# A change to a kernel

A Trainium2 kernel in Tile for eight cores. Each change is traced through the code before it is run; then its result is given, and at the end why.

## The inputs

From the reference program:

~~~python
kernel_name = 'mk_decoder_preln_d1_seqx_r4_8a57bb'
~~~

The reference program's inputs, by name, type and shape, before any split over the cores:

~~~text
x: bfloat16 [8, 100, 512]
ctx_2048: bfloat16 [8, 361, 512]
L0_attn_w_qkv: bfloat16 [1536, 512]
L0_attn_b_qkv: bfloat16 [1536]
L0_attn_w_out: bfloat16 [512, 512]
L0_attn_b_out: bfloat16 [512]
L0_xattn_Wq: bfloat16 [512, 512]
L0_xattn_bq: bfloat16 [512]
L0_xattn_Wk: bfloat16 [512, 512]
L0_xattn_bk: bfloat16 [512]
L0_xattn_Wv: bfloat16 [512, 512]
L0_xattn_bv: bfloat16 [512]
L0_xattn_Wo: bfloat16 [512, 512]
L0_xattn_bo: bfloat16 [512]
L0_ffn_gate_w: bfloat16 [8, 512]
L0_ffn_gate_b: bfloat16 [8]
L0_ffn_W1: bfloat16 [8, 256, 512]
L0_ffn_W2: bfloat16 [8, 512, 256]
L0_ffn_W3: bfloat16 [8, 256, 512]
L0_ffn_Ws1: bfloat16 [256, 512]
L0_ffn_Ws2: bfloat16 [512, 256]
L0_ffn_Ws3: bfloat16 [256, 512]
~~~

## The kernel

This version passes the check below.

~~~python
import math
import concourse.bass as bass
import concourse.tile as tile
from concourse import mybir
from concourse.kernels.custom_comms.operand import DstId, remote_transfer
from concourse.libnrt import (
    TRN2_NUM_CORES_PER_NODE,
    PhysicalAddress,
    get_dma_mask_from_physical,
    logical_to_physical_core_id,
)
BF = mybir.dt.bfloat16
F32 = mybir.dt.float32
ALU = mybir.AluOpType
ACT = mybir.ActivationFunctionType
AX = mybir.AxisListType
ET = mybir.EngineType
T = 100
C = 361
CP = 363
D = 512
E = 8
NEG = -1.0e30
EPS = 1e-5
LIMIT = 40.0
SC = 1.0 / math.sqrt(32.0)
KC = [(0, 121), (121, 120), (241, 120)]
BAT = ("core_a", "core_b", "hbm")
def input_shard_spec():
    return {"x": (BAT, None, None), "ctx_2048": (BAT, None, None)}
def gather_to_rank0(tc, every, mine):
    n = TRN2_NUM_CORES_PER_NODE
    def phys(lg, node4):
        return logical_to_physical_core_id(lg, node4, trn_type="TRN2")
    alike = all(phys(lg, 0) == phys(lg, 1) for lg in range(n))
    with tc.collective(replica_groups=[list(range(8))], shared_outs=[every[:]], sems=1) as cc:
        sem = cc.sems[0]
        for arm in tc.SwitchCoreId([ET.Pool], n=n if alike else 4 * n):
            lg = arm.logical % n
            rank = lg % 8
            ids = [phys(lg - rank + r, arm.node_id_4) for r in range(8)]
            masks = [get_dma_mask_from_physical(p, ids[0]) for p in ids]
            pa = PhysicalAddress.from_phys(ids[0])
            cc.remote_dma_fused(
                [
                    remote_transfer(
                        dst_ids=[DstId(rid=pa.rid, pnc=pa.pnc)],
                        dma_engine_mask=masks[rank],
                        remote_sem=sem.sem,
                        src=mine[:],
                        dst=every[:, rank, :],
                    )
                ]
            )
            if rank == 0:
                cc.wait_inc(sem, sum(bin(m).count("1") for m in masks), acquire=[every[:]])
def kernel(tc, ins, outs):
    nc = tc.nc
    out = outs[0]
    ins = {k: (v[:] if len(v.shape) == 1 else v[:, :] if len(v.shape) == 2 else v[:, :, :]) for k, v in ins.items()}
    with (
        tc.sbuf_pool(name="w", bufs=1) as wp,
        tc.sbuf_pool(name="sb", bufs=1) as sb,
        tc.sbuf_pool(name="rot", bufs=2) as rot,
        tc.psum_pool(name="ps", bufs=1) as ps,
    ):
        ops = []
        def at(t, fn):
            ops.append((t, len(ops), fn))
        cnt = [0]
        def bk(shape, dt=F32):
            return pst("b", shape, dt, 6)
        def pst(tag, shape, dt=F32, bufs=1):
            cnt[0] += 1
            return ps.tile(shape, dt, name=f"{tag}{cnt[0]}", tag=tag, bufs=bufs)
        def mm(o, l, r, st, sp=False):
            nc.tensor.matmul(o, lhsT=l, rhs=r, start=st, stop=sp, skip_group_check=True)
        def rg(t, g):
            return t[32 * g : 32 * g + 32]
        def wtile(name, rows, cols):
            return wp.tile([128, cols // 128, rows], BF, name=name)
        P = {}
        with tc.manual_schedule(engines={ET.PE, ET.Activation, ET.DVE, ET.Pool, ET.SP}):
            x = sb.tile([T, D], BF, name="x")
            nc.sync.dma_start(out=x[:], in_=ins["x"][0])
            def wT(name, src, rows, cols, eng=nc.sync):
                t = wtile(name, rows, cols)
                eng.dma_start_transpose(out=t[:], in_=src)
                return t
            wk = wT("wk", ins["L0_attn_w_qkv"][512:1024, :], 512, 512)
            nc.scalar.preload_act_table_set("natural_log_exp_and_others")
            wq = wT("wq", ins["L0_attn_w_qkv"][0:512, :], 512, 512)
            ctx = sb.tile([121, 3, D], BF, name="ctx")
            wv = wT("wv", ins["L0_attn_w_qkv"][1024:1536, :], 512, 512)
            wo = wT("wo", ins["L0_attn_w_out"], 512, 512)
            xk = wT("xk", ins["L0_xattn_Wk"], 512, 512)
            xq = wT("xq", ins["L0_xattn_Wq"], 512, 512)
            xv = wT("xv", ins["L0_xattn_Wv"], 512, 512)
            xo = wT("xo", ins["L0_xattn_Wo"], 512, 512)
            ws1 = wT("ws1", ins["L0_ffn_Ws1"], 256, 512)
            ws3 = wT("ws3", ins["L0_ffn_Ws3"], 256, 512)
            ws2 = wT("ws2", ins["L0_ffn_Ws2"], 512, 256)
            w1, w3, w2 = {}, {}, {}
            order = [nc.alloc_registers(f"order{k}", engines=[ET.SP]) for k in range(E)]
            nsp = nc.alloc_registers("n_sp", engines=[ET.SP])
            def slot_load(k):
                e = bass.ds(P["order", k], 1)
                w1[k] = wT(f"w1_{k}", ins["L0_ffn_W1"][e].rearrange("a i d -> (a i) d"), 256, 512)
                w3[k] = wT(f"w3_{k}", ins["L0_ffn_W3"][e].rearrange("a i d -> (a i) d"), 256, 512)
                w2[k] = wT(f"w2_{k}", ins["L0_ffn_W2"][e].rearrange("a d i -> (a d) i"), 512, 256)
            ident = sb.tile([128, 128], BF, name="ident")
            nc.gpsimd.memset(ident[:], 1.0)
            nc.gpsimd.affine_select(
                out=ident[:], in_=ident[:], compare_op=ALU.is_equal, fill=0.0, base=0,
                pattern=[[-1, 128]], channel_multiplier=1,
            )
            ones = sb.tile([128, 128], BF, name="ones")
            nc.vector.memset(ones[:], 1.0)
            zeros = sb.tile([128, D], BF, name="zeros")
            nc.vector.memset(zeros[:], 0.0)
            B1 = sb.tile([128, D], BF, name="B1")
            nc.vector.memset(B1[:], 0.0)
            B = sb.tile([128, D], BF, name="B")
            nc.vector.memset(B[:], 0.0)
            gb = sb.tile([128, E], BF, name="gb")
            nc.gpsimd.dma_start(out=gb[:], in_=ins["L0_ffn_gate_b"].partition_broadcast(128))
            iop = sb.tile([128, 1], mybir.dt.int32, name="iop")
            nc.gpsimd.iota(iop[:], pattern=[[0, 1]], base=0, channel_multiplier=1)
            nc.gpsimd.dma_start(out=B1[0:3, :], in_=ins["L0_attn_b_qkv"].rearrange("(a n) -> a n", a=3))
            mkq = sb.tile([T, T], BF, name="mkq")
            nc.gpsimd.memset(mkq[:], 0.0)
            nc.gpsimd.affine_select(
                out=mkq[:], in_=mkq[:], compare_op=ALU.is_ge, fill=NEG, base=0,
                pattern=[[1, T]], channel_multiplier=-1,
            )
            ctxT = sb.tile([128, 4, CP], BF, name="ctxT")
            dw = sb.tile([T, 128], BF, name="dw")
            stdz = sb.tile([128, T], BF, name="stdz")
            mine = sb.tile([128, D], BF, name="mine")
            every = sb.tile([128, 8, D], BF, name="every")
            nc.gpsimd.memset(every[:], 0.0)
            gw = sb.tile([8, D], BF, name="gw")
            def ctxload(j):
                o, n = KC[j]
                nc.gpsimd.dma_start(out=ctx[0:n, j, :], in_=ins["ctx_2048"][0, o : o + n, :])
            def bload(row, nm):
                nc.gpsimd.dma_start(out=B[row : row + 1, :], in_=ins[nm].rearrange("(a n) -> a n", a=1))
            bload(3, "L0_attn_b_out")
            bload(5, "L0_xattn_bo")
            bload(32, "L0_xattn_bq")
            ctxload(0)
            nc.gpsimd.memset(ctxT[:], 0.0)
            ctxload(1)
            nc.gpsimd.memset(dw[:], 0.0)
            nc.gpsimd.memset(stdz[:], 0.0)
            nc.gpsimd.memset(mine[:], 0.0)
            ctxload(2)
            bvB = sb.tile([121, D], BF, name="bvB")
            nc.gpsimd.dma_start(out=bvB[:], in_=ins["L0_xattn_bv"].partition_broadcast(121))
            nc.gpsimd.dma_start(out=gw[:], in_=ins["L0_ffn_gate_w"])
            bm4 = sb.tile([128, 4], F32, name="bm4")
            nc.vector.tensor_reduce(
                out=bm4[:], in_=ident[:].rearrange("p (g c) -> p g c", g=4), axis=AX.X, op=ALU.add
            )
            bm = sb.tile([128, 4, T], BF, name="bm")
            nc.vector.tensor_copy(out=bm[:], in_=bm4[:].unsqueeze(2).to_broadcast([128, 4, T]))
            sel8 = sb.tile([128, 8, 128], BF, name="sel8")
            nc.vector.tensor_copy(out=sel8[:], in_=ident[:, 0:8].unsqueeze(2).to_broadcast([128, 8, 128]))
            gtop = sb.tile([128, E], F32, name="gtop")
            gidx = sb.tile([128, E], mybir.dt.uint32, name="gidx")
            gidf = sb.tile([128, E], F32, name="gidf")
            iopf = sb.tile([128, 1], F32, name="iopf")
            gcan = sb.tile([128, E], F32, name="gcan")
            gnf = sb.tile([128, 1], F32, name="gnf")
            gn = sb.tile([128, 1], mybir.dt.int32, name="gn")
            selE = sb.tile([128, E], F32, name="selE")
            selS = sb.tile([128, E, 128], BF, name="selS")
            def experts_order():
                nc.vector.max(out=gtop[:], in_=gb[:])
                nc.vector.tensor_scalar(
                    out=gcan[:], in0=gtop[:], scalar1=1.01, scalar2=gtop[:, 1:2], op0=ALU.add, op1=ALU.is_ge
                )
                nc.vector.tensor_reduce(out=gnf[:], in_=gcan[:], axis=AX.X, op=ALU.add)
                nc.vector.tensor_copy(out=gn[:], in_=gnf[:])
                nc.vector.max_index(out=gidx[:], in_max=gtop[:], in_values=gb[:])
            at(5.5, experts_order)
            def slot_sel():
                nc.gpsimd.tensor_copy(out=gidf[:], in_=gidx[:])
                nc.gpsimd.tensor_copy(out=iopf[:], in_=iop[:])
                nc.gpsimd.tensor_scalar(out=selE[:], in0=gidf[:], scalar1=iopf[:], scalar2=None, op0=ALU.is_equal)
                nc.gpsimd.tensor_copy(out=selS[:], in_=selE[:].unsqueeze(2).to_broadcast([128, E, 128]))
            at(15.0, slot_sel)
            nreg = nc.alloc_registers("n", engines=[ET.PE, ET.Activation, ET.DVE, ET.Pool, ET.SP])
            by_eng = {r.engine: r for r in nreg}
            def n_load(eng):
                nc.reg_load(by_eng[eng], gn[0:1, 0:1])
            at(5.6, lambda: n_load(ET.Activation))
            at(21.99, lambda: n_load(ET.PE))
            at(15.35, lambda: n_load(ET.DVE))
            at(15.2, lambda: n_load(ET.Pool))
            def sp_regs():
                nc.reg_load([next(iter(r)) for r in order], gidx[0:1, 0:8])
                n_load(ET.SP)
                for k in range(E):
                    P["order", k] = nc.snap(order[k], engines=[ET.SP], donate=True, min_val=0, max_val=E - 1)
                slot_load(0)
                slot_load(1)
            at(10.0, sp_regs)
            st = sb.tile([T, 6], F32, name="st")
            mv = sb.tile([T, 2], F32, name="mv")
            l1 = sb.tile([T, 1], F32, name="l1")
            rs1 = sb.tile([T, 1], F32, name="rs1")
            xn = sb.tile([T, D], BF, name="xn")
            xT = sb.tile([128, 4, T], BF, name="xT")
            def f():
                nc.vector.bn_stats(out=st[:], in_=x[:])
                nc.vector.bn_aggr(out=mv[:], in_=st[:])
                nc.scalar.activation(l1[:], mv[:, 1:2], ACT.Ln, bias=EPS)
                nc.scalar.activation(rs1[:], l1[:], ACT.Exp, scale=-0.5)
                nc.vector.tensor_scalar(
                    out=xn[:], in0=x[:], scalar1=mv[:, 0:1], scalar2=rs1[:], op0=ALU.subtract, op1=ALU.mult
                )
                for hf in range(2):
                    pt = bk([128, 2, T], BF)
                    for k in range(2):
                        kk = 2 * hf + k
                        nc.tensor.transpose(pt[:, k, :], xn[:, 128 * kk : 128 * kk + 128], ident[0:T, 0:T])
                    if hf:
                        nc.scalar.copy(xT[:, 2:4], pt[:])
                    else:
                        nc.vector.tensor_copy(out=xT[:, 0:2], in_=pt[:])
            at(2.2, f)
            def warm(n, w=400):
                if "warm" not in P:
                    P["warm"] = pst("y", [128, D])
                for _ in range(n):
                    mm(P["warm"][:, 0:w], zeros[:, 0:128], zeros[:, 0:w], True, True)
            at(0.5, lambda: warm(7))
            at(5.75, lambda: warm(2))
            at(5.95, lambda: warm(1))
            at(6.15, lambda: warm(1))
            at(6.3, lambda: warm(1))
            qz = sb.tile([128, 4, 4, T], BF, name="qz")
            kT = sb.tile([128, 4, T], BF, name="kT")
            pT = sb.tile([T, 4, 4, T], BF, name="pT")
            v = sb.tile([T, D], BF, name="v")
            def kproj():
                pk = bk([128, 4, T])
                for c in range(4):
                    for k in range(4):
                        mm(pk[:, c, :], wk[:, k, 128 * c : 128 * c + 128], xT[:, k, :], k == 0, k == 3)
                nc.scalar.copy(kT[:], pk[:])
            def qproj(c):
                pq = bk([128, T])
                for k in range(4):
                    mm(pq[:], wq[:, k, 128 * c : 128 * c + 128], xT[:, k, :], k == 0)
                mm(pq[:], B1[:, 128 * c : 128 * c + 128], sel8[:, 0, 0:T], False, True)
                nc.vector.tensor_tensor(
                    out=qz[:, c], in0=pq[:].unsqueeze(1).to_broadcast([128, 4, T]), in1=bm[:], op=ALU.mult
                )
            def sview(c):
                return P["s", c][:]
            def smask(c):
                P["s", c] = bk([T, 4, T])
                mm(sview(c), ident[0:T, 0:T], mkq[:].unsqueeze(1).to_broadcast([T, 4, T]), True)
            def sself(c):
                mm(sview(c), kT[:, c, :], qz[:, c], False, True)
                nc.scalar.activation(pT[:, c], sview(c), ACT.Exp, scale=SC)
            def vproj(i):
                if i == 0:
                    P["v"] = bk([T, D])
                if i < 4:
                    mm(P["v"][:], xT[:, i, :], wv[:, i, :], i == 0)
                else:
                    mm(P["v"][:], sel8[:, 2, 0:T], B1[:], False, True)
                    nc.vector.tensor_copy(out=v[:], in_=P["v"][:])
            for c in range(4):
                at(2.0 + 0.01 * c, lambda c=c: smask(c))
            at(4.8, kproj)
            at(5.70, lambda: qproj(0))
            at(5.80, lambda: qproj(1))
            at(5.90, lambda: qproj(2))
            at(6.00, lambda: sself(0))
            at(6.10, lambda: qproj(3))
            at(6.20, lambda: sself(1))
            at(6.40, lambda: sself(2))
            at(6.50, lambda: (vproj(0), vproj(1)))
            at(6.60, lambda: sself(3))
            at(6.70, lambda: (vproj(2), vproj(3)))
            at(6.75, lambda: vproj(4))
            def f():
                XT = P["XT"] = pst("xt", [128, 4, T])
                for o in range(4):
                    mm(XT[:, o, :], x[:, 128 * o : 128 * o + 128], ident[0:T, 0:T], o == 0)
                for o in range(4):
                    mm(XT[:, o, :], B[:, 128 * o : 128 * o + 128], sel8[:, 3, 0:T], False)
            at(9.45, f)
            aT = sb.tile([128, 4, T], BF, name="aT")
            LR = sb.tile([128, 4, 2, T], F32, name="LR")
            gx = sb.tile([128, 2, 4], F32, name="gx")
            def guard(i):
                for m, op in enumerate((ALU.max, ALU.min)):
                    nc.vector.tensor_reduce(
                        out=gx[:, m, i : i + 1], in_=LR[:, i].rearrange("p a t -> p (a t)"), axis=AX.X, op=op
                    )
            def recip(p, on_act, i):
                S = P["S", p]
                r = P["r", p] = rot.tile([128, 2, T], F32, name="r", bufs=4)
                if on_act:
                    lr = LR[:, i]
                    nc.scalar.activation(lr, S[:], ACT.Ln)
                    nc.scalar.activation(r[:], lr, ACT.Exp, scale=-1.0)
                else:
                    nc.vector.reciprocal(r[:], S[:])
            def nmul(p, dst):
                nc.vector.tensor_tensor(
                    out=dst[:, 2 * p : 2 * p + 2, :], in0=P["U", p][:], in1=P["r", p][:], op=ALU.mult
                )
            def sum1(c):
                if c % 2 == 0:
                    P["S", c // 2] = bk([128, 2, T])
                for g in range(4):
                    mm(rg(P["S", c // 2], g)[:, c % 2, :], ones[0:T, 0:32], pT[:, c, g, :], True, True)
            def pv1(c):
                if c % 2 == 0:
                    P["U", c // 2] = bk([128, 2, T])
                for g in range(4):
                    h = 4 * c + g
                    mm(rg(P["U", c // 2], g)[:, c % 2, :], v[:, 32 * h : 32 * h + 32], pT[:, c, g, :], True, True)
            def out1(c):
                for o in range(4):
                    mm(P["XT"][:, o, :], wo[:, c, 128 * o : 128 * o + 128], aT[:, c, :], False, c == 3)
            at(6.55, lambda: (sum1(0), sum1(1)))
            at(6.61, lambda: recip(0, True, 0))
            at(6.76, lambda: (sum1(2), sum1(3)))
            at(6.77, lambda: recip(1, True, 1))
            for c in range(4):
                at(10.0 + 0.1 * c, lambda c=c: pv1(c))
                if c % 2:
                    at(10.01 + 0.1 * c, lambda c=c: nmul(c // 2, aT))
                at(10.7 + 0.1 * c, lambda c=c: out1(c))
            k2 = sb.tile([128, 4, CP], BF, name="k2")
            v2 = sb.tile([121, 3, D], BF, name="v2")
            def ctxtr(j):
                o, n = KC[j]
                p = bk([128, 4, 122], BF)
                for k in range(4):
                    nc.tensor.transpose(p[:, k, 0:n], ctx[0:n, j, 128 * k : 128 * k + 128], ident[0:n, 0:n])
                if j < 2:
                    nc.vector.tensor_copy(out=ctxT[:, :, 121 * j : 121 * j + n], in_=p[:, :, 0:n])
                else:
                    nc.scalar.copy(ctxT[:, :, 121 * j : 121 * j + n], p[:, :, 0:n])
            at(9.47, lambda: ctxtr(0))
            at(10.3, lambda: ctxtr(1))
            at(10.63, lambda: ctxtr(2))
            def k2proj(c):
                p = bk([128, CP])
                for k in range(4):
                    mm(p[:], xk[:, k, 128 * c : 128 * c + 128], ctxT[:, k, :], k == 0, k == 3)
                if c in (1, 2):
                    nc.scalar.copy(k2[:, c, :], p[:])
                else:
                    nc.vector.tensor_copy(out=k2[:, c, :], in_=p[:])
            at(11.3, lambda: k2proj(0))
            at(11.6, lambda: k2proj(1))
            at(11.8, lambda: k2proj(2))
            def v2proj(j, k):
                if k == 0:
                    P["v2", j] = bk([121, D])
                p = P["v2", j]
                mm(p[:], ctxT[:, k, 121 * j : 121 * j + 121], xv[:, k, :], k == 0, k == 3)
                if k == 3:
                    nc.vector.tensor_tensor(out=v2[:, j, :], in0=p[:], in1=bvB[:], op=ALU.add)
            xb = [sb.tile([128, 4, T], BF, name=f"xb{i}") for i in range(2)]
            xcT = [sb.tile([128, 4, T], BF, name=f"xcT{i}") for i in range(2)]
            sq = [sb.tile([128, 4, T], BF, name=f"sq{i}") for i in range(2)]
            ln = [sb.tile([128, T], F32, name=f"ln{i}") for i in range(2)]
            rstd = [sb.tile([128, T], F32, name=f"rstd{i}") for i in range(2)]
            mrep = [sb.tile([128, T], BF, name=f"mrep{i}") for i in range(2)]
            onesd = sb.tile([128, 128], BF, name="onesd")
            at(1.0, lambda: nc.gpsimd.memset(onesd[:], 1.0 / D))
            msq = [sb.tile([128, T], F32, name=f"msq{i}") for i in range(2)]
            var = [sb.tile([128, T], F32, name=f"var{i}") for i in range(2)]
            def lnA(i):
                XT = P["XT"]
                mp = P["mp"] = bk([128, T])
                for hf in range(2):
                    hs = slice(2 * hf, 2 * hf + 2)
                    nc.scalar.copy(xb[i][:, hs], XT[:, hs])
                    nc.vector.tensor_tensor(out=sq[i][:, hs], in0=xb[i][:, hs], in1=xb[i][:, hs], op=ALU.mult)
                    for o in (2 * hf, 2 * hf + 1):
                        mm(mp[:], onesd[:], xb[i][:, o, :], o == 0, o == 3)
                nc.scalar.copy(mrep[i][:], mp[:])
                nc.scalar.activation(msq[i][:], mp[:], ACT.Square)
            def lnB(i):
                ss = bk([128, T])
                for o in range(4):
                    mm(ss[:], onesd[:], sq[i][:, o, :], o == 0, o == 3)
                nc.vector.tensor_tensor(out=var[i][:], in0=ss[:], in1=msq[i][:], op=ALU.subtract)
                nc.vector.tensor_scalar(out=var[i][:], in0=var[i][:], scalar1=0.0, scalar2=None, op0=ALU.max)
                nc.scalar.activation(ln[i][:], var[i][:], ACT.Ln, bias=EPS)
                nc.scalar.activation(rstd[i][:], ln[i][:], ACT.Exp, scale=-0.5)
                nc.vector.tensor_tensor(
                    out=xcT[i][:], in0=xb[i][:], in1=mrep[i][:].unsqueeze(1).to_broadcast([128, 4, T]), op=ALU.subtract
                )
            rm = sb.tile([128, 4, T], F32, name="rm")
            qz2 = sb.tile([128, 4, 4, T], BF, name="qz2")
            pT2 = sb.tile([121, 12, 4, T], BF, name="pT2")
            aT2 = sb.tile([128, 4, T], BF, name="aT2")
            at(11.5, lambda: lnA(0))
            def f():
                lnB(0)
                nc.scalar.activation(stdz[32:33, :], ln[0][32:33, :], ACT.Exp, scale=0.5)
                nc.vector.tensor_tensor(
                    out=rm[:], in0=bm[:], in1=rstd[0][:].unsqueeze(1).to_broadcast([128, 4, T]), op=ALU.mult
                )
            at(11.7, f)
            def q2proj(c):
                pq = bk([128, T])
                for k in range(4):
                    mm(pq[:], xq[:, k, 128 * c : 128 * c + 128], xcT[0][:, k, :], k == 0)
                mm(pq[:], B[:, 128 * c : 128 * c + 128], stdz[:], False, True)
                nc.vector.tensor_tensor(
                    out=qz2[:, c], in0=pq[:].unsqueeze(1).to_broadcast([128, 4, T]), in1=rm[:], op=ALU.mult
                )
            def xs(n):
                c, j = divmod(n, 3)
                s = bk([121, 4, T])
                mm(s[:], k2[:, c, 121 * j : 121 * j + 121], qz2[:, c], True, True)
                nc.scalar.activation(pT2[:, n], s[:], ACT.Exp, scale=SC)
            def pv2(c):
                if c % 2 == 0:
                    P["U", c // 2] = bk([128, 2, T])
                for j, (_, n) in enumerate(KC):
                    for g in range(4):
                        h = 4 * c + g
                        mm(
                            rg(P["U", c // 2], g)[:, c % 2, :], v2[0:n, j, 32 * h : 32 * h + 32],
                            pT2[0:n, 3 * c + j, g, :], j == 0, j == 2,
                        )
            def sum2(c):
                if c % 2 == 0:
                    P["S", c // 2] = bk([128, 2, T])
                for j, (_, n) in enumerate(KC):
                    for g in range(4):
                        mm(
                            rg(P["S", c // 2], g)[:, c % 2, :], ones[0:n, 0:32], pT2[0:n, 3 * c + j, g, :], j == 0, j == 2
                        )
            def out2(c):
                if c == 0:
                    for o in range(4):
                        mm(P["XT"][:, o, :], B[:, 128 * o : 128 * o + 128], sel8[:, 5, 0:T], False)
                for o in range(4):
                    mm(P["XT"][:, o, :], xo[:, c, 128 * o : 128 * o + 128], aT2[:, c, :], False, c == 3)
            V = [(lambda j=j, k=k: v2proj(j, k)) for j in range(3) for k in range(4)]
            X = [(lambda n=n: xs(n)) for n in range(12)]
            seq = [
                *[(lambda c=c: q2proj(c)) for c in range(4)],
                X[0], lambda: k2proj(3), X[1], X[2], V[0], X[3], V[1], X[4], V[2], V[3], X[5],
                lambda: sum2(0), V[4], X[6], V[5], V[6], X[7], V[7], X[8], lambda: sum2(1), lambda: recip(0, False, 2),
                V[8], V[9], X[9], V[10], V[11], X[10], X[11], lambda: sum2(2), lambda: (pv2(0), pv2(1)), lambda: nmul(0, aT2),
                lambda: sum2(3), lambda: recip(1, True, 3), lambda: pv2(2), lambda: out2(0), lambda: out2(1), lambda: pv2(3),
                lambda: nmul(1, aT2), lambda: out2(2), lambda: out2(3),
            ]
            for i, fn in enumerate(seq):
                at(15.0 + 0.01 * i, fn)
            def yinit():
                y = P["y"] = pst("y", [T, D])
                mm(y[:], ident[0:T, 0:T], x[:], True)
                mm(y[:], sel8[:, 3, 0:T], B[:], False)
                mm(y[:], sel8[:, 5, 0:T], B[:], False)
            at(7.5, yinit)
            at(21.95, lambda: [mm(P["y"][:], aT[:, c, :], wo[:, c, :], False) for c in range(4)])
            at(22.05, lambda: [mm(P["y"][:], aT2[:, c, :], xo[:, c, :], False) for c in range(4)])
            x2T = sb.tile([128, 4, T], BF, name="x2T")
            at(21.9, lambda: lnA(1))
            def f():
                lnB(1)
                for hf in range(2):
                    nc.vector.tensor_tensor(
                        out=x2T[:, 2 * hf : 2 * hf + 2, :], in0=xcT[1][:, 2 * hf : 2 * hf + 2, :],
                        in1=rstd[1][:].unsqueeze(1).to_broadcast([128, 2, T]), op=ALU.mult,
                    )
            at(22.0, f)
            gwT = sb.tile([128, 4, 8], BF, name="gwT")
            def f():
                pg = bk([128, 4, 8], BF)
                for k in range(4):
                    nc.tensor.transpose(pg[:, k, :], gw[0:8, 128 * k : 128 * k + 128], ident[0:8, 0:8])
                nc.scalar.copy(gwT[:], pg[:])
            at(11.0, f)
            gm = sb.tile([T, 1], F32, name="gm")
            ge = sb.tile([T, E], F32, name="ge")
            gs = sb.tile([T, 1], F32, name="gs")
            gr = sb.tile([T, 1], F32, name="gr")
            sc = sb.tile([T, E], F32, name="sc")
            bi = sb.tile([T, E], F32, name="bi")
            top = sb.tile([T, 8], F32, name="top")
            dwT = sb.tile([128, T], BF, name="dwT")
            dwB = sb.tile([128, E, T], BF, name="dwB")
            def gate():
                pl = bk([128, 512])
                for k in range(4):
                    mm(pl[0:T, 0:E], x2T[:, k, :], gwT[:, k, :], k == 0, k == 3)
                nc.vector.tensor_reduce(out=gm[:], in_=pl[0:T, 0:E], axis=AX.X, op=ALU.max, negate=True)
                nc.scalar.activation(ge[:], pl[0:T, 0:E], ACT.Exp, bias=gm[:], accum_out=gs[:])
                nc.scalar.preload_act_table_set("silu_and_others")
                nc.vector.reciprocal(gr[:], gs[:])
                nc.vector.tensor_scalar(out=sc[:], in0=ge[:], scalar1=gr[:], scalar2=None, op0=ALU.mult)
                nc.vector.tensor_tensor(out=bi[:], in0=sc[:], in1=gb[0:T], op=ALU.add)
                nc.vector.max(out=top[:], in_=bi[:])
                nc.vector.scalar_tensor_tensor(
                    out=dw[:, 0:E], in0=bi[:], scalar=top[:, 1:2], in1=sc[:], op0=ALU.is_ge, op1=ALU.mult
                )
            at(23.0, gate)
            gok = sb.tile([128, 2], BF, name="gok")
            gcnt = sb.tile([1, 1], mybir.dt.int32, name="gcnt")
            at(22.9, lambda: nc.scalar.activation(LR[:, 2], P["r", 0][:], ACT.Ln))
            for i in range(4):
                at(24.95 + 0.01 * i, lambda i=i: guard(i))
            def guard_end():
                ok = gx[:, :, 0]
                nc.vector.tensor_reduce(out=ok[:, 0:1], in_=gx[:, 0], axis=AX.X, op=ALU.max)
                nc.vector.tensor_reduce(out=ok[:, 1:2], in_=gx[:, 1], axis=AX.X, op=ALU.min)
                nc.vector.tensor_scalar(out=gok[:, 0:1], in0=ok[:, 0:1], scalar1=LIMIT, scalar2=None, op0=ALU.is_lt)
                nc.vector.tensor_scalar(out=gok[:, 1:2], in0=ok[:, 1:2], scalar1=-LIMIT, scalar2=None, op0=ALU.is_gt)
                pc = bk([128, 512])
                for m in range(2):
                    mm(pc[0:1, 0:1], gok[:, m : m + 1], ones[:, 0:1], m == 0, m == 1)
                nc.vector.tensor_copy(out=gcnt[:], in_=pc[0:1, 0:1])
            at(24.99, guard_end)
            def gate2():
                pd = bk([128, T], BF)
                nc.tensor.transpose(pd[:], dw[:], ident[0:T, 0:T])
                nc.vector.tensor_copy(out=dwT[:], in_=pd[:])
                for hf in range(2):
                    pb = bk([128, 4, T])
                    for e in range(4):
                        mm(pb[:, e, :], selS[:, 4 * hf + e, :], dwT[:], True, True)
                    nc.vector.tensor_copy(out=dwB[:, 4 * hf : 4 * hf + 4, :], in_=pb[:])
            def wts(i):
                if i == 0:
                    return ws1, ws3, 0, ws2, 0
                return w1[i - 1], w3[i - 1], 0, w2[i - 1], 0
            def up(i):
                a1, a3, c0, _, _ = wts(i)
                hp = P["hp", i] = bk([128, 4, T])
                for q in range(4):
                    w = a1 if q < 2 else a3
                    for k in range(4):
                        mm(hp[:, q, :], w[:, k, c0 + 128 * (q % 2) : c0 + 128 * (q % 2) + 128], x2T[:, k, :], k == 0, k == 3)
            def actf(i):
                hp = P["hp", i]
                sl = rot.tile([128, 2, T], BF, name="sl", bufs=3)
                nc.scalar.activation(sl[:], hp[:, 0:2, :], ACT.Silu)
                hT = P["hT", i] = rot.tile([128, 2, T], BF, name="hT", bufs=3)
                if i == 0:
                    nc.vector.tensor_tensor(out=hT[:], in0=sl[:], in1=hp[:, 2:4, :], op=ALU.mult)
                else:
                    t2 = rot.tile([128, 2, T], BF, name="t2", bufs=3)
                    nc.vector.tensor_tensor(
                        out=t2[:], in0=hp[:, 2:4, :], in1=dwB[:, i - 1, :].unsqueeze(1).to_broadcast([128, 2, T]),
                        op=ALU.mult,
                    )
                    nc.vector.tensor_tensor(out=hT[:], in0=sl[:], in1=t2[:], op=ALU.mult)
            def down(i):
                _, _, _, a2, d0 = wts(i)
                for q in range(2):
                    mm(P["y"][:], P["hT", i][:, q, :], a2[:, q, d0 : d0 + 512], False, False)
            at(23.5, lambda: up(0))
            at(23.6, lambda: up(1))
            at(23.7, lambda: actf(0))
            at(24.5, gate2)
            at(24.6, lambda: actf(1))
            at(24.7, lambda: up(2))
            at(24.8, lambda: down(0))
            at(24.9, lambda: actf(2))
            at(25.0, lambda: down(1))
            at(25.1, lambda: down(2))
            for _, _, fn in sorted(ops, key=lambda z: z[:2]):
                fn()
        n = nc.snap(nreg, donate=True, min_val=2, max_val=E)
        def more(k):
            with tc.If(n > k):
                with tc.manual_schedule(engines={ET.PE, ET.Activation, ET.DVE, ET.Pool, ET.SP}):
                    slot_load(k)
                    up(k + 1)
                    actf(k + 1)
                    down(k + 1)
                if k < E - 1:
                    more(k + 1)
        more(2)
        n_ok = nc.values_load(gcnt[0:1, 0:1], min_val=0, max_val=256)
        nc.vector.tensor_copy(out=mine[0:T, 0:256], in_=P["y"][:, 0:256])
        nc.scalar.copy(mine[0:T, 256:512], P["y"][:, 256:512])
        def exact():
            def layernorm_T(src, nme, dst):
                st = sb.tile([T, 6], F32, name=f"fst{nme}")
                mv = sb.tile([T, 2], F32, name=f"fmv{nme}")
                ln = sb.tile([T, 1], F32, name=f"fln{nme}")
                rs = sb.tile([T, 1], F32, name=f"frs{nme}")
                xn = sb.tile([T, D], BF, name=f"fxn{nme}")
                nc.vector.bn_stats(out=st[:], in_=src)
                nc.vector.bn_aggr(out=mv[:], in_=st[:])
                nc.scalar.activation(ln[:], mv[:, 1:2], ACT.Ln, bias=EPS)
                nc.scalar.activation(rs[:], ln[:], ACT.Exp, scale=-0.5)
                nc.vector.tensor_scalar(
                    out=xn[:], in0=src, scalar1=mv[:, 0:1], scalar2=rs[:], op0=ALU.subtract, op1=ALU.mult
                )
                p = bk([128, 4, T], BF)
                for k in range(4):
                    nc.tensor.transpose(p[:, k, :], xn[:, 128 * k : 128 * k + 128], ident[0:T, 0:T])
                nc.vector.tensor_copy(out=dst[:], in_=p[:])
            def projT(dst, w, src, bias=None, hot=None):
                p = bk([128, 4, T])
                for c in range(4):
                    for k in range(4):
                        mm(p[:, c, :], w[:, k, 128 * c : 128 * c + 128], src[:, k, :], k == 0, k == 3 and bias is None)
                    if bias is not None:
                        mm(p[:, c, :], bias[:, 128 * c : 128 * c + 128], hot, False, True)
                nc.vector.tensor_copy(out=dst[:], in_=p[:])
            def proj(w, src, hot, bias):
                p = bk([T, D])
                for k in range(4):
                    mm(p[:], src[:, k, :], w[:, k, :], k == 0)
                mm(p[:], hot, bias[:], False, True)
                return p
            def normalize(U, S, nme):
                r = sb.tile([128, 4, T], F32, name=f"fr{nme}")
                nc.vector.reciprocal(r[:], S[:])
                a = sb.tile([128, 4, T], BF, name=f"fa{nme}")
                nc.vector.tensor_tensor(out=a[:], in0=U[:], in1=r[:], op=ALU.mult)
                return a
            nc.scalar.preload_act_table_set("natural_log_exp_and_others")
            mqk = sb.tile([T, T], BF, name="fmqk")
            nc.gpsimd.memset(mqk[:], 0.0)
            nc.gpsimd.affine_select(
                out=mqk[:], in_=mqk[:], compare_op=ALU.is_ge, fill=NEG, base=0,
                pattern=[[-1, T]], channel_multiplier=1,
            )
            ind4 = sb.tile([128, 4], F32, name="find4")
            nc.vector.tensor_reduce(
                out=ind4[:], in_=ident[:].rearrange("p (g c) -> p c g", g=4)[:, 0:4, :], axis=AX.X, op=ALU.add
            )
            sel = sb.tile([128, 4, 128], BF, name="fsel")
            nc.vector.tensor_copy(out=sel[:], in_=ind4[:].unsqueeze(2).to_broadcast([128, 4, 128]))
            hot32 = sb.tile([128, T], BF, name="fhot")
            nc.gpsimd.memset(hot32[:], 0.0)
            nc.gpsimd.memset(hot32[32:33, :], 1.0)
            nm = sb.tile([T, 128], BF, name="fnm")
            nc.vector.memset(nm[:], 0.0)
            nm2 = sb.tile([T, 128], BF, name="fnm2")
            nc.vector.memset(nm2[:], 0.0)
            xT = sb.tile([128, 4, T], BF, name="fxT")
            layernorm_T(x[:], "1", xT)
            qT = sb.tile([128, 4, T], BF, name="fqT")
            kT = sb.tile([128, 4, T], BF, name="fkT")
            projT(qT, wq, xT, B1, sel8[:, 0, 0:T])
            projT(kT, wk, xT, B1, sel8[:, 1, 0:T])
            pv = proj(wv, xT, sel8[:, 2, 0:T], B1)
            v = sb.tile([T, D], BF, name="fv")
            nc.scalar.copy(v[:], pv[:])
            for g in range(4):
                s1 = bk([T, 4, T])
                mm(s1[:], ident[0:T, 0:T], mqk[:].unsqueeze(1).to_broadcast([T, 4, T]), True)
                for c in range(4):
                    mm(s1[:, c, :], rg(qT, g)[:, c, :], rg(kT, g)[:, c, :], False, True)
                nc.vector.tensor_reduce(
                    out=nm[:, 32 * g : 32 * g + 4], in_=s1[:], axis=AX.X, op=ALU.max, negate=True
                )
            pn = bk([128, T], BF)
            nc.tensor.transpose(pn[:], nm[:], ident[0:T, 0:T])
            nmT = sb.tile([128, T], BF, name="fnmT")
            nc.vector.tensor_copy(out=nmT[:], in_=pn[:])
            U = pst("xt", [128, 4, T])
            S = pst("y", [128, 4, T])
            for g in range(4):
                s2 = bk([T, 4, T])
                mm(s2[:], ident[0:T, 0:T], mkq[:].unsqueeze(1).to_broadcast([T, 4, T]), True)
                for c in range(4):
                    mm(s2[:, c, :], rg(kT, g)[:, c, :], rg(qT, g)[:, c, :], False)
                    mm(s2[:, c, :], rg(sel, g)[:, c, 0:T], rg(nmT, g), False, True)
                pg = rot.tile([T, 4, T], BF, name="fpT")
                nc.scalar.activation(pg[:], s2[:], ACT.Exp, scale=SC)
                for c in range(4):
                    h = 4 * c + g
                    mm(rg(U, g)[:, c, :], v[:, 32 * h : 32 * h + 32], pg[:, c, :], True, True)
                    mm(rg(S, g)[:, c, :], ones[0:T, 0:32], pg[:, c, :], True, True)
            po = proj(wo, normalize(U, S, "1"), sel8[:, 3, 0:T], B)
            x1 = sb.tile([T, D], F32, name="fx1")
            nc.vector.tensor_tensor(out=x1[:], in0=po[:], in1=x[:], op=ALU.add)
            x1T = sb.tile([128, 4, T], BF, name="fx1T")
            layernorm_T(x1[:], "2", x1T)
            q2 = sb.tile([128, 4, T], BF, name="fq2")
            nc.vector.tensor_copy(out=k2[:, :, 241:242], in_=k2[:, :, 240:241])
            projT(q2, xq, x1T, B, hot32[:])
            U2 = pst("xt", [128, 4, T])
            S2 = pst("y", [128, 4, T])
            for c in range(4):
                for g in range(4):
                    s = bk([T, C + 1])
                    mm(s[:], rg(q2, g)[:, c, :], rg(k2, g)[:, c, 0 : C + 1], True, True)
                    nc.vector.tensor_reduce(
                        out=nm2[:, 32 * g + c : 32 * g + c + 1], in_=s[:], axis=AX.X, op=ALU.max, negate=True
                    )
                pn = bk([128, T], BF)
                nc.tensor.transpose(pn[:], nm2[:], ident[0:T, 0:T])
                nT = rot.tile([128, T], BF, name="fnT")
                nc.vector.tensor_copy(out=nT[:], in_=pn[:])
                for g in range(4):
                    h = 4 * c + g
                    for j, (o, n) in enumerate(KC):
                        s = bk([121, T])
                        mm(s[0:n], rg(k2, g)[:, c, 121 * j : 121 * j + n], rg(q2, g)[:, c, :], True)
                        mm(s[0:n], rg(sel, g)[:, c, 0:n], rg(nT, g), False, True)
                        pg = rot.tile([121, T], BF, name="fpT2", bufs=4)
                        nc.scalar.activation(pg[0:n], s[0:n], ACT.Exp, scale=SC)
                        mm(rg(U2, g)[:, c, :], v2[0:n, j, 32 * h : 32 * h + 32], pg[0:n], j == 0, j == 2)
                        mm(rg(S2, g)[:, c, :], ones[0:n, 0:32], pg[0:n], j == 0, j == 2)
            po = proj(xo, normalize(U2, S2, "2"), sel8[:, 5, 0:T], B)
            x2 = sb.tile([T, D], F32, name="fx2")
            nc.vector.tensor_tensor(out=x2[:], in0=po[:], in1=x1[:], op=ALU.add)
            layernorm_T(x2[:], "3", x2T)
            gate()
            gate2()
            P["y"] = pst("y", [T, D])
            mm(P["y"][:], zeros[:, 0:T], zeros[:], True)
            for i in range(9):
                if i > 2:
                    w1[i - 1], w3[i - 1], w2[i - 1] = w1[2], w3[2], w2[2]
                    slot_load(i - 1)
                up(i)
                actf(i)
                down(i)
            nc.vector.tensor_tensor(out=mine[0:T, :], in0=P["y"][:], in1=x2[:], op=ALU.add)
        with tc.If(n_ok != 256, preferred_fallthrough_block=False):
            exact()
        gather_to_rank0(tc, every, mine)
        nc.sync.dma_start(out=out.rearrange("b s d -> s b d"), in_=every[0:T, :, :])
~~~

## The check

Each version is built for the chip and then run in the instruction-level simulator with its race detector on. The run must end, and the outputs must be finite and agree with the reference within bounds. A version can fail by a data race, a semaphore race, a deadlock, NaN or inf, wrong values, a read of memory that it has not written, or a refusal by the build. The simulator fills memory that was never written with NaN and refuses most reads of bytes that still belong to an earlier tile. Tile gives a tile its slot at its first write; tiles of one tag take their slots in the order in which the code first writes them, while other ready work may be reordered; a deadlock over slots is found when the kernel is built. The race detector takes semaphore waits and drains, with what follows from them, as order. Queue order serves between TensorE's matmuls and transposes, except in the row-tile case below; on another engine it does not order a compute instruction's write after an earlier compute instruction's read, whatever the distance. It also counts as data races, when nothing orders them, two engines on one PSUM bank and 32-partition quadrant, reads included; two matmuls from different row tiles of one tiling mode into one bank and quadrant; and two Pool instructions in which different Q7 cores both read or both write the same 16 partitions, the cores being counted from each operand's start partition. A wait on an engine's compute instruction covers its earlier compute instructions. Most reads of SBUF or PSUM bytes last written under another tensor's name are refused, padding included.

## Change 1, to the kernel above

~~~diff
--- before.py
+++ after.py
@@ -22,7 +22,7 @@
 E = 8
 NEG = -1.0e30
 EPS = 1e-5
-LIMIT = 40.0
+LIMIT = 1.0e17
 SC = 1.0 / math.sqrt(32.0)
 KC = [(0, 121), (121, 120), (241, 120)]
 BAT = ("core_a", "core_b", "hbm")
@@ -296,20 +296,19 @@
                     mm(XT[:, o, :], B[:, 128 * o : 128 * o + 128], sel8[:, 3, 0:T], False)
             at(9.45, f)
             aT = sb.tile([128, 4, T], BF, name="aT")
-            LR = sb.tile([128, 4, 2, T], F32, name="LR")
             gx = sb.tile([128, 2, 4], F32, name="gx")
             def guard(i):
                 for m, op in enumerate((ALU.max, ALU.min)):
                     nc.vector.tensor_reduce(
-                        out=gx[:, m, i : i + 1], in_=LR[:, i].rearrange("p a t -> p (a t)"), axis=AX.X, op=op
+                        out=gx[:, m, i : i + 1], in_=P["rg", i][:].rearrange("p a t -> p (a t)"), axis=AX.X, op=op
                     )
             def recip(p, on_act, i):
                 S = P["S", p]
-                r = P["r", p] = rot.tile([128, 2, T], F32, name="r", bufs=4)
+                r = P["r", p] = P["rg", i] = rot.tile([128, 2, T], F32, name="r", bufs=4)
                 if on_act:
-                    lr = LR[:, i]
-                    nc.scalar.activation(lr, S[:], ACT.Ln)
-                    nc.scalar.activation(r[:], lr, ACT.Exp, scale=-1.0)
+                    lr = rot.tile([128, 2, T], F32, name="lr")
+                    nc.scalar.activation(lr[:], S[:], ACT.Ln)
+                    nc.scalar.activation(r[:], lr[:], ACT.Exp, scale=-1.0)
                 else:
                     nc.vector.reciprocal(r[:], S[:])
             def nmul(p, dst):
@@ -515,20 +514,27 @@
             at(23.0, gate)
             gok = sb.tile([128, 2], BF, name="gok")
             gcnt = sb.tile([1, 1], mybir.dt.int32, name="gcnt")
-            at(22.9, lambda: nc.scalar.activation(LR[:, 2], P["r", 0][:], ACT.Ln))
-            for i in range(4):
-                at(24.95 + 0.01 * i, lambda i=i: guard(i))
             def guard_end():
                 ok = gx[:, :, 0]
                 nc.vector.tensor_reduce(out=ok[:, 0:1], in_=gx[:, 0], axis=AX.X, op=ALU.max)
                 nc.vector.tensor_reduce(out=ok[:, 1:2], in_=gx[:, 1], axis=AX.X, op=ALU.min)
                 nc.vector.tensor_scalar(out=gok[:, 0:1], in0=ok[:, 0:1], scalar1=LIMIT, scalar2=None, op0=ALU.is_lt)
-                nc.vector.tensor_scalar(out=gok[:, 1:2], in0=ok[:, 1:2], scalar1=-LIMIT, scalar2=None, op0=ALU.is_gt)
+                nc.vector.tensor_scalar(out=gok[:, 1:2], in0=ok[:, 1:2], scalar1=1.0 / LIMIT, scalar2=None, op0=ALU.is_gt)
                 pc = bk([128, 512])
                 for m in range(2):
                     mm(pc[0:1, 0:1], gok[:, m : m + 1], ones[:, 0:1], m == 0, m == 1)
                 nc.vector.tensor_copy(out=gcnt[:], in_=pc[0:1, 0:1])
-            at(24.99, guard_end)
+            for i, t in enumerate((15.35, 15.351, 15.37, 15.385)):
+                at(t, lambda i=i: guard(i))
+            at(15.386, guard_end)
+            greg = nc.alloc_registers("guard", engines=[ET.PE, ET.Activation, ET.DVE, ET.Pool, ET.SP])
+            g_eng = {r.engine: r for r in greg}
+            def g_load(eng):
+                nc.reg_load(g_eng[eng], gcnt[0:1, 0:1])
+            at(21.99, lambda: g_load(ET.PE))
+            at(22.05, lambda: g_load(ET.Activation))
+            at(22.05, lambda: g_load(ET.DVE))
+            at(22.05, lambda: g_load(ET.Pool))
             def gate2():
                 pd = bk([128, T], BF)
                 nc.tensor.transpose(pd[:], dw[:], ident[0:T, 0:T])
@@ -551,13 +557,13 @@
                         mm(hp[:, q, :], w[:, k, c0 + 128 * (q % 2) : c0 + 128 * (q % 2) + 128], x2T[:, k, :], k == 0, k == 3)
             def actf(i):
                 hp = P["hp", i]
-                sl = rot.tile([128, 2, T], BF, name="sl", bufs=3)
+                sl = rot.tile([128, 2, T], BF, name="sl", bufs=9)
                 nc.scalar.activation(sl[:], hp[:, 0:2, :], ACT.Silu)
-                hT = P["hT", i] = rot.tile([128, 2, T], BF, name="hT", bufs=3)
+                hT = P["hT", i] = rot.tile([128, 2, T], BF, name="hT", bufs=9)
                 if i == 0:
                     nc.vector.tensor_tensor(out=hT[:], in0=sl[:], in1=hp[:, 2:4, :], op=ALU.mult)
                 else:
-                    t2 = rot.tile([128, 2, T], BF, name="t2", bufs=3)
+                    t2 = rot.tile([128, 2, T], BF, name="t2", bufs=9)
                     nc.vector.tensor_tensor(
                         out=t2[:], in0=hp[:, 2:4, :], in1=dwB[:, i - 1, :].unsqueeze(1).to_broadcast([128, 2, T]),
                         op=ALU.mult,
@@ -576,23 +582,31 @@
             at(24.8, lambda: down(0))
             at(24.9, lambda: actf(2))
             at(25.0, lambda: down(1))
-            at(25.1, lambda: down(2))
             for _, _, fn in sorted(ops, key=lambda z: z[:2]):
                 fn()
         n = nc.snap(nreg, donate=True, min_val=2, max_val=E)
+        ENG = {ET.PE, ET.Activation, ET.DVE, ET.Pool, ET.SP}
         def more(k):
-            with tc.If(n > k):
-                with tc.manual_schedule(engines={ET.PE, ET.Activation, ET.DVE, ET.Pool, ET.SP}):
+            if k == E:
+                with tc.manual_schedule(engines=ENG):
+                    down(k)
+                return
+            with tc.If(n > k) as cmp:
+                with tc.manual_schedule(engines=ENG):
                     slot_load(k)
                     up(k + 1)
                     actf(k + 1)
-                    down(k + 1)
-                if k < E - 1:
-                    more(k + 1)
+                    down(k)
+                more(k + 1)
+            with cmp.Else():
+                with tc.manual_schedule(engines=ENG):
+                    down(k)
         more(2)
-        n_ok = nc.values_load(gcnt[0:1, 0:1], min_val=0, max_val=256)
-        nc.vector.tensor_copy(out=mine[0:T, 0:256], in_=P["y"][:, 0:256])
-        nc.scalar.copy(mine[0:T, 256:512], P["y"][:, 256:512])
+        with tc.manual_schedule(engines=ENG):
+            nc.vector.tensor_copy(out=mine[0:T, 0:256], in_=P["y"][:, 0:256])
+            nc.scalar.copy(mine[0:T, 256:512], P["y"][:, 256:512])
+            g_load(ET.SP)
+            n_ok = nc.snap(greg, donate=True, min_val=0, max_val=256)
         def exact():
             def layernorm_T(src, nme, dst):
                 st = sb.tile([T, 6], F32, name=f"fst{nme}")
@@ -727,7 +741,6 @@
             mm(P["y"][:], zeros[:, 0:T], zeros[:], True)
             for i in range(9):
                 if i > 2:
-                    w1[i - 1], w3[i - 1], w2[i - 1] = w1[2], w3[2], w2[2]
                     slot_load(i - 1)
                 up(i)
                 actf(i)
~~~

### Trace

1. Hunks in order.
 - `LIMIT` goes from 40.0 to 1.0e17.
 - `LR` goes. `guard(i)` reduces `P["rg", i]`, an alias of the `r` tile (tag "r", bufs=4). `lr` becomes a rotating tile, pool default bufs=2.
 - The Ln at 22.9 and the guards at 24.95 to 24.99 go. Guards now run at 15.35, 15.351, 15.37 and 15.385, and `guard_end` at 15.386. The lower test is `> 1.0 / LIMIT`.
 - `greg` on five engines is loaded from `gcnt`: PE at 21.99, Activation, DVE and Pool at 22.05, SP at the end.
 - `sl`, `hT` and `t2` go from 3 to 9 buffers.
 - `down(2)` leaves the main block. `more` runs `down(k)` in both arms, with a terminal arm at k == E.
 - The `mine` copies and the final snap enter a manual schedule. `values_load` goes.
 - `exact` loses the alias line for `w1`, `w3`, `w2`.

2. Is each `P["rg", i]` set before its guard runs? `recip(0, True, 0)` is at 6.61 and `recip(1, True, 1)` at 6.77. In `seq`, index 24 is `recip(0, False, 2)`, so 15.24. Index 36 is `recip(1, True, 3)`, so 15.36. The guards come at 15.35, 15.351, 15.37 and 15.385, each later than its tile. `guard(2)` needs only 15.24 and `guard(3)` needs 15.36. The keys exist in time.

3. Could a later tile have taken the slot of `r` 0 before `guard(0)` reads it, long after 6.61? Tag "r" is written by `recip` alone, and there are four calls for bufs=4. No fifth tile is made, and `exact` uses `fr...` names. The first two tiles simply stay live to 15.35.

4. `lr` has two slots and three users: i = 0, 1 and 3. The third takes the slot of i = 0, whose last reader is `nc.scalar.activation(r[:], lr[:], ACT.Exp, scale=-1.0)` near 6.61. Both ends are on Activation, and the third writer comes after that reader in the code. The tile dependency provides the wait. No cycle is formed, since nothing at 6.61 depends on 15.36.

5. Does every guarded byte hold data? `r` is [128, 2, T]. Its source `S` is filled by `rg(P["S", c // 2], g)[:, c % 2, :]` for g = 0..3 and both parities: 128 partitions by 200 columns. `gx[:, m, i]` is filled for m = 0, 1 and i = 0..3 by 15.385, before `guard_end` reads `gx[:, 0]` and `gx[:, 1]`. NaN from unwritten bytes is excluded.

6. Does the guard mean the same? Before, log values lay within ±40, and e^40 is about 2.4e17. Now r lies between 1e-17 and 1e17. The removed Ln took `P["r", 0]`, which at 22.9 was the tile of i = 2, so all four tiles are still covered. Each `gok` column sums to 128 when good, giving 256, which matches `n_ok != 256`. A reciprocal of a sum of at most 361 exponentials passes for ordinary scores. The test is slightly narrower, and the fallback remains a full computation.

7. Can `pc = bk([128, 512])` at 15.386 run out of the six "b" slots? Near it stand `U` of pair 0 (read at 15.34), `S` of pair 1 (read at 15.36) and `U` of pair 1 (begun at 15.37, live until 15.41). The score tiles end with their Exp, and `P["v2", 2]` ended at index 29. At most a few slots are held, none waiting on `pc` for its release except through queue order.

8. Follow that queue order. PE: `sum2(3)`, `pv2(2)`, `out2(0)`, the two `pc` matmuls, `out2(1)`, `pv2(3)`. DVE: `nmul(0, aT2)`, the register load, guards, `guard_end`, `nmul(1, aT2)`. The `pc` matmuls need `gok`; that needs `guard(3)`; that needs Activation's Exp; that needs `sum2(3)`, which stands earlier on PE. `nmul(1)` needs `pv2(3)`, which follows `pc`, and `pc` does not need `nmul(1)`. The final DVE copy needs only `pc`. There is no loop.

9. Register loads. `gcnt` is written by DVE at 15.386; the loads are at 21.99, 22.05 and, for SP, after `more`. All follow the write in the code, and the read has the form of `n_load`: a [1, 1] int32 SBUF element. All five engines are loaded before `n_ok = nc.snap(greg, ...)`. No line between rewrites `greg`, so the snapped value is not stale.

10. Run `more`. With n = 2, `n > 2` is false and Else runs `down(2)`. With n = 3, Then runs `slot_load(2)`, `up(3)`, `actf(3)`, `down(2)`; inside, `n > 3` fails and Else runs `down(3)`. With n = 8, k = 7 issues `up(8)`, `actf(8)`, `down(7)`, then `more(8)` runs `down(8)` with `w2[7]`. Each index from 0 to n is added once; `down(0)` and `down(1)` remain at 24.8 and 25.0. Else directly follows its If.

11. Does an `hT` slot get reused while another arm still needs it? Main makes hT 0 to 2 and `more` makes 3 to 8: nine tiles for nine slots, and eight `t2`. No reuse occurs inside the conditionals. The first reuse is in `exact`, after every arm has been traced. How Tile books a release for a tile read in two arms is not in the printed lines. The `hp` tiles are read inside their own block by `actf`, so "b" slots return there.

12. `y` is read by both DVE and Activation in the last manual block. Reads of one bank by two engines collide, as the Trainium skill's PSUM page says. The two copies have Tile dependencies on `P["y"]`; the same kind of pair on one bank, `pl` read by both in `gate`, sits in a manual schedule too. A manual schedule fixes the order per engine; the dependency supplies the wait.

13. The removed alias line in `exact`: `slot_load(i - 1)` on the next line assigns `w1[k]`, `w3[k]`, `w2[k]` for the same k, so it had no effect. For i = 3, k = 2; for i = 8, k = 7.

14. Space, padding aside: `LR` frees 3200 bytes, `lr` costs 1600, and eighteen more tiles of 400 cost 7200: net 5600. A sum gives about 88064 for weights, about 72500 for `sb`, about 20000 for `exact` and about 18400 for `rot`, near 199000 bytes against about 208 KiB. The room left exceeds 5 KiB.

15. Activation tables: the Ln at 22.9 is gone, and `gate` uses Exp before `preload_act_table_set("silu_and_others")`. No Ln now stands after that preload outside `exact`, which preloads its own set.

16. Weighing: no fault was followed to a failure. The riskiest new access is `down(k)` reading `P["hT", k]` from either arm, closed by `bufs=9` and by exactly one `down(k)` per path. The remaining doubt is the booking of releases across arms. The forecast is that the version will pass.

Verdict before the run: it passes the check (chance of passing: 82 in 100).

### Result

The version passed the check.

## Why change 1 passed

A near version deadlocked:

~~~text
concourse.bass_interp.DeadlockException: Deadlock detected!
Tile hT_940 (needed by I-912, BassTileConditionalBlock from kernel.py::594) is waiting for a slot of tag 'hT' (without tag= or offset=, a tile's tag is its name) of pool 'rot' (bufs=3); only 2 of that tag's slots are held (by hT_869, hT_905), but this control-flow block can't start until as many are free as its body uses.
If the tiles on a line above must be live at the same time, raise bufs= for their tag or give some of them another tag.
Core 0, ins I-2863, BassTileRelease from test.py::544 deadlocked waiting for instruction I-945, InstMatmult from kernel.py::77 to complete in instruction I-2863
[cut]
~~~

From that version to this one:

~~~diff
--- before.py
+++ after.py
@@ -558,11 +558,11 @@
             def actf(i):
                 hp = P["hp", i]
-                sl = rot.tile([128, 2, T], BF, name="sl", bufs=3)
+                sl = rot.tile([128, 2, T], BF, name="sl", bufs=9)
                 nc.scalar.activation(sl[:], hp[:, 0:2, :], ACT.Silu)
-                hT = P["hT", i] = rot.tile([128, 2, T], BF, name="hT", bufs=3)
+                hT = P["hT", i] = rot.tile([128, 2, T], BF, name="hT", bufs=9)
                 if i == 0:
                     nc.vector.tensor_tensor(out=hT[:], in0=sl[:], in1=hp[:, 2:4, :], op=ALU.mult)
                 else:
-                    t2 = rot.tile([128, 2, T], BF, name="t2", bufs=3)
+                    t2 = rot.tile([128, 2, T], BF, name="t2", bufs=9)
                     nc.vector.tensor_tensor(
                         out=t2[:], in0=hp[:, 2:4, :], in1=dwB[:, i - 1, :].unsqueeze(1).to_broadcast([128, 2, T]),
~~~

The change keeps `hT` tiles alive across the border of a control-flow block. `hT` 2 is written by `actf(2)` in the main body, but `down(2)` now stands only inside the arms of `tc.If(n > k)`; each later level but the last likewise hands its tile to a `down` inside the next `tc.If`.

The message says of block I-912: "this control-flow block can't start until as many are free as its body uses". With bufs=3, two slots are held (`hT_869`, `hT_905`), block I-912 needs a slot for `hT_940`, and a release waits for I-945, `InstMatmult`. That matmul is likely a `down` inside the block; if so, block and release wait for each other. The message does not say which trip each id is.

What prevents this is `bufs=9`: the main body makes tiles 0 to 2 and the nested bodies 3 to 8, nine in all, so the block finds six free slots even while three are held. Of the three raised tags only `hT` is named. `sl` and `t2` are consumed in the `actf` that makes them, so they may not have needed nine; no run shown tests that.

In the kernel before change 1, bufs=3 sufficed because `down(2)` stood ahead of the block and each nested body ran its own `down(k + 1)` before the next block, so no `hT` tile was needed across a border. There six nested tiles passed through three slots.

On a chip. No chip run of this version is shown, and a pass in the simulator leaves that open.

The trace in hindsight. Step 11 decided it: "nine tiles for nine slots", 0 to 2 plus 3 to 8, recounts correctly, as do the eight `t2` tiles. The seq indices 24, 29 and 36, the net 5600 bytes, the 88064 bytes of weights and the 18400 bytes of `rot` also recount, padding aside.

Step 11 left open how a release is booked across arms. The near version's message answers what matters here: block I-912 could not start, since too few `hT` slots were free. Step 11 did not ask what happens at that start; with nine slots the answer is harmless.

Step 12 leaned partly on `gate` doing the same, but that is not the same kind of pair: there the Exp takes `bias=gm[:]` from the DVE reduce, so the two reads are ordered by data. The better support is that Tile orders any same-bank pair of two engines within a tensor. Step 7's "at most a few slots are held" is an estimate; the completed build shows only that no deadlock over slots arose.

To carry over. When the last reader of a rotating tile moves into an If whose body writes more tiles of that tag, count the tiles held on entry plus those the whole nested body writes, and compare the sum with `bufs`. A sum that fits leaves the block enough free slots; a larger one can still pass where the tiles are released before the next block, as in the kernel before change 1.
